# A change to a kernel

A Trainium2 kernel in raw Bass. Each change is traced through the code before it is run; then its result is given, and at the end why.

## The inputs

The reference program's inputs, by name, type and shape:

~~~text
x: float32 [4, 512, 128]
ctx_1024: float32 [4, 32, 128]
mask_BxSxS2_bf1: bool [4, 512, 32]
mask_BxS2_bf1: bool [4, 32]
mask_BxS2_ff1: float32 [4, 32]
L0_xattn_qkv_w: float32 [384, 128]
L0_xattn_qkv_b: float32 [384]
L0_xattn_sa_out_w: float32 [128, 128]
L0_xattn_sa_out_b: float32 [128]
L0_xattn_in_proj_w: float32 [384, 128]
L0_xattn_in_proj_b: float32 [384]
L0_xattn_mha_out_w: float32 [128, 128]
L0_xattn_mha_out_b: float32 [128]
L0_xattn_lin1_w: float32 [512, 128]
L0_xattn_lin1_b: float32 [512]
L0_xattn_lin2_w: float32 [128, 512]
L0_xattn_lin2_b: float32 [128]
L0_xattn_ln1_g: float32 [128]
L0_xattn_ln1_b: float32 [128]
L0_xattn_ln2_g: float32 [128]
L0_xattn_ln2_b: float32 [128]
L0_xattn_ln3_g: float32 [128]
L0_xattn_ln3_b: float32 [128]
L0_ffn_w_switch: float32 [128, 8]
L0_ffn_b_switch: float32 [8]
L0_ffn_w1: float32 [8, 128, 512]
L0_ffn_b1: float32 [8, 512]
L0_ffn_w2: float32 [8, 512, 128]
L0_ffn_b2: float32 [8, 128]
L1_xattn_Wq: float32 [128, 128]
L1_xattn_Wkv: float32 [128, 256]
L1_xattn_Wo: float32 [128, 128]
L1_ffn_slot_query: float32 [1, 16, 128]
L1_ffn_d_Wq: float32 [128, 128]
L1_ffn_d_Wk: float32 [128, 128]
L1_ffn_d_Wv: float32 [128, 128]
L1_ffn_d_Wo: float32 [128, 128]
L1_ffn_d_bq: float32 [128]
L1_ffn_d_bk: float32 [128]
L1_ffn_d_bv: float32 [128]
L1_ffn_d_bo: float32 [128]
L1_ffn_c_Wq: float32 [128, 128]
L1_ffn_c_Wk: float32 [128, 128]
L1_ffn_c_Wv: float32 [128, 128]
L1_ffn_c_Wo: float32 [128, 128]
L1_ffn_c_bq: float32 [128]
L1_ffn_c_bk: float32 [128]
L1_ffn_c_bv: float32 [128]
L1_ffn_c_bo: float32 [128]
L1_ffn_e_ln_g: float32 [16, 128]
L1_ffn_e_ln_b: float32 [16, 128]
L1_ffn_e_W1: float32 [16, 128, 512]
L1_ffn_e_b1: float32 [16, 512]
L1_ffn_e_Wg: float32 [16, 128, 512]
L1_ffn_e_bg: float32 [16, 512]
L1_ffn_e_W2: float32 [16, 512, 128]
L1_ffn_e_b2: float32 [16, 128]
L2_xattn_Wq: float32 [64, 128]
L2_xattn_Wk: float32 [64, 128]
L2_xattn_Wv: float32 [64, 128]
L2_xattn_Wout: float32 [128, 64]
L2_ffn_w_g: float32 [128, 8]
L2_ffn_c_fc: float32 [8, 128, 512]
L2_ffn_c_proj: float32 [8, 512, 128]
L3_xattn_wq: float32 [128, 128]
L3_xattn_bq: float32 [128]
L3_xattn_wk: float32 [128, 128]
L3_xattn_bk: float32 [128]
L3_xattn_wv: float32 [128, 128]
L3_xattn_bv: float32 [128]
L3_xattn_wo: float32 [128, 128]
L3_xattn_bo: float32 [128]
L3_ffn_router_w: float32 [8, 128]
L3_ffn_w1: float32 [8, 128, 256]
L3_ffn_b1: float32 [8, 256]
L3_ffn_w2: float32 [8, 256, 128]
L3_ffn_b2: float32 [8, 128]
~~~

## The kernel

This version passes the check below. Parts that the changes do not touch are left out, as marked.

~~~python
from contextlib import ExitStack
import numpy as np
import concourse.bass as bass
from concourse import mybir
ALU = mybir.AluOpType
ACT = mybir.ActivationFunctionType
AX = mybir.AxisListType
F32 = mybir.dt.float32
BF16 = mybir.dt.bfloat16
F32R = mybir.dt.float32r
U8 = mybir.dt.uint8
U32 = mybir.dt.uint32
P = 128
B = 4
S = 512
D = 128
NK = 32
C = S // P
# ... lines 19 to 22 left out
CAP0 = int(0.5 * B * S / E)
CAP2 = int(2 * 1.25 * B * S / E)
# ... lines 25 to 27 left out
ATT = {
# ... lines 29 to 32 left out
    "L3": dict(H=16, nk=NK, dh=8, scale=8 ** -0.5),
# ... lines 34 to 43 left out
BY_DIM = ("L0", "CB", "L3")
# ... lines 45 to 52 left out
SEQ0 = [("stats", None, "x"), ("scale", "xn"), ("fuse",), ("turn", "xn", D, None, None), ("keys",), ("out", "L0so"),
        ("stats", "out", "r"), ("scale", "xn"), ("turn", "xn", D, "1", "mo"), ("heads",), ("project", "L0q"),
        *attention("L0"),
        ("out", "L0o"),
        ("stats", "out", "r"), ("scale", "xn"), ("turn", "xn", D, "2", "l2"), *[("up", f) for f in range(4)], ("down",),
        ("stats", "out", "r"), ("scale", "x3"), ("gain",), ("stats", "x3", "x"), ("scale", "xn"),
        ("turn", "xn", D, None, None), ("router", "wr0"),
        ("choose", "m0"), ("count", "m0"), ("place", "m0"), ("invert",)]
SEQ1 = [("stats", "m0", "x"), ("scale", "xn"), ("turn", "xn", D, None, None), *folded("L1"),
        ("stats", "out2", "x"), ("scale", "xn"), ("turn", "xn", D, None, "CB"), ("project", "Dk"), ("values",),
        ("dscore", 0), ("dscore", 1), ("dturn", 0), ("dturn", 1), ("daverage",)]
SEQ2 = [("project", "CBq"), *attention("CB"), ("out", "CBo"),
        ("stats", "out", "x"), ("scale", "xn"), ("turn", "xn", D, None, None), *folded("L2"),
        ("stats", "out2", "x"), ("scale", "xs"), ("turn", "xs", D, None, None), ("router", "wr2"),
        ("choose", "m2"), ("count", "m2"), ("place", "m2")]
SEQ3 = [("stats", "m2", "x"), ("scale", "xn"), ("turn", "xn", D, None, "L3"), ("project", "L3q"), *attention("L3"),
        ("out", "L3o"), ("stats", "out", "x"), ("scale", "xn"), ("turn", "xn", D, None, None), ("router", "wr3")]
# ... lines 70 to 75 stand in the diff
WHOLE_TURN = sum(q[0] == "turn" for q in SEQ0 + SEQ1 + SEQ2) - 1
LAST_TURN = sum(q[0] == "turn" for q in SEQ0 + SEQ1 + SEQ2 + SEQ3) - 1
TURNS_TO_SLOTS = sum(q[0] == "turn" for q in SEQ0 + SEQ1)
def wavefront(make, seq):
    stages = [make[name](*how) if name in make else None for name, *how in seq]
    for step in range(len(stages) + B - 1):
        for t in reversed(range(B)):
            if 0 <= step - t < len(stages) and stages[step - t]:
                stages[step - t](t)
SQUARES = [("L0v", 128), ("L0so", 128), ("L0q", 128), ("L0k", 128), ("L0mv", 128), ("L0o", 128),
           ("L0l1", 512), ("L0l2", 512),
# ... lines 87 to 109 left out
def slot_rows(a):
# ... lines 111 to 115 left out
def places(fields):
    at, out = 0, {}
    for name, n in fields:
        out[name] = (at, at + n)
        at += n
    return out, at
# ... lines 122 to 127 left out
def constants():
    out = np.zeros((P, CON_N), np.float32)
    p = np.arange(P)
    out[:, slice(*CON_AT["ident"])] = np.eye(P)
    out[:, slice(*CON_AT["tri"])] = p[:, None] <= p[None, :]
    out[:, slice(*CON_AT["ones"])] = 1.0
    out[:, slice(*CON_AT["first"])] = E - np.arange(E)
    out[:, slice(*CON_AT["pair"])] = np.stack([p[:, None] + 0 * np.arange(B * C), 1 + np.arange(B * C) + 0 * p[:, None]], axis=2).reshape(P, 2 * B * C)
    out[:, slice(*CON_AT["base2"])] = CAP2 * np.arange(E) - 1 - SKIP
    out[:, slice(*CON_AT["tokid"])] = p[:, None] + P * np.arange(B * C)
    out[:, slice(*CON_AT["pos"])] = p[:, None] + P * np.arange(5)
    out[:, slice(*CON_AT["parity"])] = p[:, None] // NK % 2 == np.arange(2)
    out[:, slice(*CON_AT["chunk"])] = (p[:, None] // E) % C == np.arange(C)
    for n in BY_DIM:
        a = ATT[n]
        out[:, slice(*CON_AT[n + "_of"])] = p[:, None] // a["nk"] == np.arange(a["hb"] * a["dh"]) // a["dh"]
        sel = p[:, None] // a["nk"] == np.arange(a["hb"])
        out[:, slice(*CON_AT[n + "_sel"])] = np.where(sel, 1.0, 0.0)
    for n, a in ATT.items():
        out[:, slice(*CON_AT[n + "_dim"])] = (p[:, None] // a["dh"]) == np.arange(a["H"])
    return out
def head_signs():
    out = np.zeros((16, NEG_N), np.float32)
    for n in BY_DIM:
        a = ATT[n]
        of = np.arange(a["R"])[None, :] // a["nk"] == np.arange(a["H"])[:, None]
        out[:a["H"], slice(*NEG_AT[n])] = np.where(of, -1.0, 0.0)
    return out
def build(nc, ins, out):
    ctx = ExitStack()
    with ctx:
        def sb(name, shape, dt=F32):
            return ctx.enter_context(nc.sbuf_tensor(name, shape, dt))
        def under(name, shape, dt=F32R):
            with nc.sbuf_tensor(name, shape, dt) as t:
                return t
        def sem(name):
            return ctx.enter_context(nc.semaphore(name))
# ... lines 166 to 169 left out
        xnR = under("xnR", [P, B, S])
        xn = sb("xn", [P, B * C, D])
        xTR = under("xTR", [P, B, S])
        xT = sb("xT", [P, B, S])
        qTR = under("qTR", [P, B, S])
        qT = sb("qT", [P, B, S])
        bigR = under("bigR", [P, 4, B, S])
        rank_hot = under("rank_hot", [P, B * C, P], BF16)
        big = sb("big", [P, 4, B, S])
        qR = bigR[:, 3, :, :]
        mT = bigR[0:16, 3, :, :]
        sq = sb("sq", [P, SQ_N])
        wout2 = sb("wout2", [64, D])
        col = sb("col", [P, COL_N])
        row = sb("row", [P, ROW_N])
        con = sb("con", [P, CON_N])
        mask_tok = sb("mask_tok", [P, B * C, NK], U8)
        mask2 = sb("mask2", [P, B, NK], U8)
        mask3 = sb("mask3", [P, B, NK])
        mask3c = sb("mask3c", [P, B])
        b2m0 = sb("b2m0", [E, D])
        b2m3 = sb("b2m3", [P, D])
# ... lines 192 to 198 stand in the diff
        lng = sb("lng", [P, D])
        lnb = sb("lnb", [P, D])
        KB, KR, VB = {}, {}, {}
        NL0, NL2 = B * ATT["L0"]["R"], B * NK
        kvR = under("kvR", [P, B, ATT["L3"]["R"]])
        table = under("table", [P, 2 * B * C * E + P], BF16)
# ... lines 205 to 211 stand in the diff
            KB[n] = by_b(kv[:, 0:B * a["R"]])
            KR[n] = by_b(kr[:, 0:B * a["R"]])
            VB[n] = kv[:, NL0:NL0 + B * D].rearrange("p (b w) -> p b w", b=B)
        KR["L3"] = kvR
        KF = {n: sb("kf_" + n, [P, B, ATT[n]["R"]]) for n in ("L1", "L2")}
        VF = {"L1": sb("vf_L1", [P, B, D]), "L2": sb("vf_L2", [P, B, 2 * D])}
        rz = sb("rz", [P, S])
        ring_flat = ring[:, :, :].rearrange("p a b -> p (a b)")
        w3 = moe_w[:, 0:E // 2, :].rearrange("p a (c n) -> p (a c) n", c=2)
        w1_high = {"m2": ring_r[:, :, :].rearrange("p a b -> p (a b)")[:, 0:E * 512].rearrange("p (e n) -> p e n", e=E),
                   "m3": moe_r[:, E // 2:E // 2 + E // 4, :].rearrange("p a (c n) -> p (a c) n", c=4)}
        w1_low = {"m2": moe_r[:, :, 0:512],
                  "m3": moe_r[:, 0:E // 2, :].rearrange("p a (c n) -> p (a c) n", c=2)[:, :, 0:256]}
        VB["L3"] = ring_flat[:, E * 512:E * 512 + B * D].rearrange("p (b w) -> p b w", b=B)
        KB["L3"] = r.rearrange("p (b c) d -> p b (c d)", b=B)
# ... lines 227 to 281 left out
        hTm = xn[:, 0:8, :].rearrange("p a b -> p (a b)")[:, 0:QK * QT]
        uTm = flat[:, 0:4 * QK * QT].rearrange("p (f n) -> p f n", f=4)
        uu, gg, eu, eg, eb1, ebg = (flat[:, 4096 + 512 * j:4608 + 512 * j] for j in range(6))
# ... lines 285 to 293 left out
        row_d = nc.dram_tensor("row0", (B * S, D), F32, kind="Internal").ap()
        tok_d = {"m2": nc.dram_tensor("tok2", (E * CAP2, D + 1), F32, kind="Internal").ap()}
        res_d = {"m0": nc.dram_tensor("res0", (B * S, D), F32, kind="Internal").ap(),
                 "m2": nc.dram_tensor("res2", (2 * B * S, D), F32, kind="Internal").ap()}
        ps = [ctx.enter_context(nc.psum_tensor(f"ps{i}", [P, 512], F32)) for i in range(8)]
        ld_vo = sem("ld_vo")
        ld_w = sem("ld_w")
        ld_w2 = sem("ld_w2")
        ld_c = sem("ld_c")
        ld_r0, ld_r = sem("ld_r0"), sem("ld_r")
        fuse_mm, fused = sem("fuse_mm"), sem("fused")
        ld_s = sem("ld_s")
        ld_m0 = sem("ld_m0")
        ld_m2 = sem("ld_m2")
        ld_m3 = sem("ld_m3")
# ... lines 309 to 315 stand in the diff
        gy_mm, gy_sb = sem("gy_mm"), sem("gy_sb")
        gy_st = [sem("gy_st0"), sem("gy_st1")]
        def tile_sems(name):
# ... lines 319 to 325 stand in the diff
        tok_ready, turned, xT_ready = sem("tok_ready"), sem("turned"), sem("xT_ready")
        qR_ready = sem("qR_ready")
        proj_mm, proj_ready = sem("proj_mm"), sem("proj_ready")
        out_mm = sem("out_mm")
        kv_rep, k_mm, k_sb, v_mm, v_sb, kv_ready = (sem(n) for n in ("kv_rep", "k_mm", "k_sb", "v_mm", "v_sb", "kv_ready"))
        s_mm, s_max = tile_sems("s_mm"), tile_sems("s_max")
        m_turned, mT_ready = sem("m_turned"), sem("mT_ready")
        blk_mm, blk_sb = tile_sems("blk_mm"), tile_sems("blk_sb")
        av_mm = sem("av_mm")
        f_mm, f_sb, f_exp = sem("f_mm"), sem("f_sb"), sem("f_exp")
        z_mm, mixed = sem("z_mm"), sem("mixed")
        h_mm, h_act, y_mm, y_used = sem("h_mm"), sem("h_act"), sem("y_mm"), sem("y_used")
        lg_mm, oh_ready, cum_mm = sem("lg_mm"), sem("oh_ready"), sem("cum_mm")
        gate_e, gate_ep, gate_ready, gT_mm, gT_sb, gb_mm = (sem(n) for n in ("gate_e", "gate_ep", "gate_ready", "gT_mm", "gT_sb", "gb_mm"))
        dq_mm, qblk_ready, dv_mm, dv_sb, da_mm, att_ready = (
            sem(n) for n in ("dq_mm", "qblk_ready", "dv_mm", "dv_sb", "da_mm", "att_ready"))
        dmax, dnorm, dp_mm, dp_sb = (tile_sems(n) for n in ("dmax", "dnorm", "dp_mm", "dp_sb"))
        nm_ready, tok_act = sem("nm_ready"), sem("tok_act")
        kb_ready, kr_ready, b3_in, split = sem("kb_ready"), sem("kr_ready"), sem("b3_in"), sem("split")
# ... lines 345 to 352 stand in the diff
            lo, hi = COL_AT[name]
            return col[:, lo + i:lo + i + (n or 1)]
        def ROW(name):
            return row[:, slice(*ROW_AT[name])]
        def K(name):
            return con[:, slice(*CON_AT[name])]
        ident = K("ident")
        def bc(ap, shape, axes):
            for i in axes:
                ap = ap.unsqueeze(i)
            return ap.to_broadcast(shape)
        units0 = {"m0": 0, "whole": 4 * E, "m2": 4 * E + C * B}
        done0 = {"m0": 0, "whole": E, "m2": E + B}
        cols = lambda c: slice(P * c, P * c + P)
        KV = {"L0": 0, "CB": 1, "L3": 2}
        vf_t = {"L1": rep[:, :, :].rearrange("p b (c h k) -> p b c h k", c=2, h=2),
                "L2": vr[0:64, :, :].rearrange("p b (c k) -> p b c k", c=C)}
        keys_in = V("ctxT", 0, B * NK)
        block = ctx.enter_context(nc.Block())
        def by_expert(ap):
# ... lines 373 to 381 stand in the diff
            a["nb"] = a["cap"] // P
            a["n"] = E - a["whole"]
            a["steps"] = a["cap"] // P
            a["groups"] = a["n"] // a["eg"]
            a["gb"] = a["nb"] * a["eg"]
            a["pieces"] = 1 if a["cap"] <= 512 else 2
            a["N"] = a["cap"] // a["pieces"]
        def soft(name, t):
            return big[:, 0, t, 0:C * ATT[name]["R"]].rearrange("p (c h k) -> p c h k", c=C, h=ATT[name]["H"])
        def probs_T(t, c):
            return big[:, 2:4, t, :].rearrange("p g (c n) -> p g c n", c=C)[:, :, c, :]
        def moe_load(sp, name, w, F, done):
            for e in range(E):
                sp.dma_start(w[:, e, 0:F], ins[name + "w1"][e]).then_inc(done, 16)
                sp.dma_start(w[:, e, F:2 * F].rearrange("p (c n) -> p c n", n=D),
                             ins[name + "w2"][e].rearrange("(c p) n -> p c n", p=P)).then_inc(done, 16)
        whole_low = kr[:, :].rearrange("p (a n) -> p a n", a=2)
        whole_y = xn
        def stores(name, experts):
            before = 0 if name == "m0" else 16 * PLACED["m0"]["nb"] * E // 2
            return before + 16 * PLACED[name]["nb"] * experts
        @block.sync
        def _(sp):
            for t in range(B):
                sp.dma_start(x[:, C * t:C * t + C, :], ins["x"][t].rearrange("(c p) d -> p c d", p=P)).then_inc(ld_x[t], 16)
            sp.dma_start(row[:, 0:ROW_1], ins["row"][:, 0:ROW_1].to_broadcast([P, ROW_1])).then_inc(ld_r0, 16)
            sp.dma_start(sq[:, SQ_AT["L0q"][0]:SQ_AT["L0o"][1]], ins["sq"][:, SQ_AT["L0q"][0]:SQ_AT["L0o"][1]]).then_inc(ld_w, 16)
            sp.dma_start(row[:, ROW_1:], ins["row"][:, ROW_1:].to_broadcast([P, ROW_N - ROW_1])).then_inc(ld_r, 16)
            sp.dma_start(neg_in, ins["neg"]).then_inc(ld_r, 16)
            sp.dma_start(sq[:, SQ_AT["L0o"][1]:], ins["sq"][:, SQ_AT["L0o"][1]:]).then_inc(ld_w2, 16)
            sp.dma_start(wout2[:, :], ins["wout2"]).then_inc(ld_w2, 16)
            moe_load(sp, "m0", moe_w, 512, ld_m0)
            sp.wait_ge(zeroed, 1)
            for name, a in PLACED.items():
                nb = E * a["nb"]
                if name == "m2":
                    sp.dma_start(tok_d[name].rearrange("(p b) d -> p b d", b=nb), bc(zero[:, :], [P, nb, D + 1], [1])).then_inc(cleared, 16)
                nb = a["ranks"] * B * C
                sp.dma_start(res_d[name].rearrange("(p b) d -> p b d", b=nb), bc(zero[:, 0:D], [P, nb, D], [1])).then_inc(cleared, 16)
            sp.dma_start(mask_tok[:, :, :], ins["mask"].rearrange("b (c p) k -> p (b c) k", p=P)).then_inc(ld_s, 16)
            sp.dma_start(mask2[:, :, :], ins["mask2"].to_broadcast([P, B * NK]).rearrange("p (b k) -> p b k", b=B)).then_inc(ld_s, 16)
            sp.dma_start(mask3[:, :, :], ins["mask3"].to_broadcast([P, B * NK]).rearrange("p (b k) -> p b k", b=B)).then_inc(ld_s, 16)
            sp.dma_start(mask3c[:, :], ins["mask3c"]).then_inc(ld_s, 16)
            sp.dma_start(b2m0[:, :], ins["m0b2"]).then_inc(ld_s, 16)
            sp.dma_start(b2m3[:, :], ins["m3b2"]).then_inc(ld_s, 16)
            sp.dma_start(sqrow[:, :], ins["sqrow"]).then_inc(ld_s, 16)
            sp.dma_start(lng[:, :], ins["lng"]).then_inc(ld_s, 16)
            sp.dma_start(lnb[:, :], ins["lnb"]).then_inc(ld_s, 16)
# ... lines 430 to 436 stand in the diff
                        sp.dma_start(w.rearrange("p (c n) -> p c n", c=4),
                                     ins["ew2"][j - 2 * SE].rearrange("(c p) n -> p c n", p=P)).then_inc(ld_e[q % SLOT_BUFS], 16)
            def rows_away():
# ... lines 440 to 446 stand in the diff
                if name == "m2":
                    sp.wait_ge(sent, SENT)
                for g in range(a["groups"] if name == "m2" else 0):
                    if g >= 2:
                        sp.wait_ge(gT_s, g0 + g - 1)
                    rows = slice((a["whole"] + g) * a["gb"] * P, (a["whole"] + g + 1) * a["gb"] * P)
                    sp.dma_start(xg[:, g % 2, 0:a["gb"] * (D + 1)].rearrange("p (b d) -> p b d", d=D + 1),
                                 tok_d[name][rows, :].rearrange("(b p) d -> p b d", p=P)).then_inc(g_ld[g % 2], 16)
                for i in range(2):
                    sp.wait_ge(gy_st[i], stores(name, (a["n"] + 1 - i) // 2))
                for t in range(B):
                    for q in range(a["ranks"]):
                        rows = slice(q * B * S + t * S, q * B * S + (t + 1) * S)
                        sp.dma_start(yg[:, q, C * t:C * t + C, :], res_d[name][rows, :].rearrange("(c p) d -> p c d", p=P)).then_inc(back[t], 16)
            for q in range(RING):
                slot_load(q)
            rows_away()
            placed_traffic("m0", 0)
# ... lines 465 to 472 stand in the diff
            sp.wait_ge(ey_use, EY_ALL)
            moe_load(sp, "m2", moe_w, 512, ld_m2)
            placed_traffic("m2", 1)
# ... lines 476 to 483 stand in the diff
            n = dict(turn=0, proj=0, smax=0, att=0, blk=0, g=0, h=0, normed=0, after_average=0, mix=0)
            source = {"xn": xn, "xs": xs}
            wq = {"L0q": W("L0q"), "Dk": W("Dk"), "CBq": W("CBq"), "L3q": W("L3q")}
            wout = {"L0so": W("L0v"), "L0o": W("L0o"), "CBo": W("CBo"), "L3o": W("L3o")}
            wr = {k: W(k) for k in ("wr0", "wr2", "wr3")}
            def turn(src, width, affine, fold):
                k = n["turn"]
                n["turn"] += 1
                normed = None if n["after_average"] else n["normed"] - 1
                n["after_average"] = 0
# ... lines 494 to 552 left out
            def score(name, u):
# ... lines 554 to 557 left out
                def stage(t):
                    if u == 0:
# ... lines 560 to 562 left out
                        if name == "L3":
# ... lines 564 to 566 left out
                    for i in range(cpu):
                        o = ps[2 * t + u % 2][:, i * R:(i + 1) * R]
                        if name == "L3":
                            mm(o, row0_r[:, :].to_broadcast([P, P]), bc(m3r[:, t, :], [P, H, NK], [1]), start=True, stop=False)
                        last = mm(o, qR[0:PD, t, cols(u * cpu + i)], KR[name][0:PD, t, 0:R], start=name != "L3", stop=True)
# ... lines 572 to 582 left out
            def prob(name, g0):
# ... lines 584 to 588 left out
                def stage(t):
# ... lines 590 to 595 left out
                    for g in range(g0, g0 + m):
                        mine = slice(rows * g, rows * (g + 1))
# ... lines 598 to 634 left out
            def fout(name):
                k = n["turn"] - 1
                def stage(t):
                    pe.wait_ge(xT_ready, 4 * k + t + 1)
                    for i in range(ATT[name]["H"]):
                        for j in range(2):
                            half_ = slice(64 * j, 64 * j + 64)
# ... lines 642 to 690 left out
            def count(name):
                k = 0 if name == "m0" else 1
                def stage(t):
                    pe.wait_ge(oh_ready, 4 * k + t + 1)
                    if name == "m0" and t == 0:
# ... lines 696 to 704 left out
            def invert():
                def stage(t):
# ... lines 707 to 711 left out
                    if t == B - 1:
                        last.then_inc(inv_mm, 1)
# ... lines 714 to 746 left out
            def fold_weights():
# ... lines 748 to 751 left out
                low, high = slice(0, 64), slice(64, P)
# ... lines 753 to 779 left out
            def whole_expert(loaded):
                pe.wait_ge(loaded, 32 * E)
                pe.wait_ge(split, 8)
                def hidden(t):
                    pe.wait_ge(low_ready, t + 1)
                    for f in range(4):
                        if t >= 1:
                            pe.wait_ge(h_act, n["h"] - 3)
                        product(ps[2 + f][:, :], w1_high["m2"][:, 0, cols(f)], w1_low["m2"][:, 0, cols(f)],
# ... lines 789 to 791 left out
                def results(t, units):
# ... lines 793 to 795 left out
                    for c in range(C):
                        for f in range(4):
                            last = mm(ps[6 + t % 2][:, cols(c)], hid[:, t % 2, f, cols(c)], moe_w[:, 0, 512 + P * f:512 + P * f + P],
# ... lines 799 to 805 left out
            def placed(name, k, loaded, bias, prepares):
                a = PLACED[name]
                nb, gb, eg, N = a["nb"], a["gb"], a["eg"], a["N"]
                if name == "m2":
# ... lines 810 to 812 left out
                if name == "m0":
                    mm(ps[2][:, 0:SLOTS], W("Dq"), V("sqT", 0, SLOTS), start=True, stop=True).then_inc(dq_mm, 1)
                    fold_weights()
                if name == "m2":
# ... lines 817 to 819 left out
                if name == "m2":
# ... lines 821 to 824 left out
                if name == "m2":
                    pe.wait_ge(split, 8)
                def turn_group(g):
                    if name == "m2":
                        pe.wait_ge(g_ld[g % 2], 16 * (g // 2 + 1))
                    else:
                        pe.wait_ge(r_ld[g], 16 * gb)
                    if g >= 1:
                        pe.wait_ge(gT_s, g0 + g)
                    for b in range(gb):
                        last = nc.tensor.transpose(ps[b // 4][:, cols(b % 4)], xg[:, g % 2, b * (D + 1):b * (D + 1) + D] if name == "m2" else xg0[:, g * gb + b, :], ident)
                    last.then_inc(gT_m, 1)
                    n["g"] += 1
                def hidden(i):
                    g, e = i // eg, i + a["whole"]
                    pe.wait_ge(gT_s, g0 + g + 1)
                    at = (i % eg) * a["cap"]
                    if name == "m0" and i == 0:
                        pe.wait_ge(qblk_ready, 1)
                    for f in range(4):
                        if name == "m0" and i == 0 and f == 3:
                            pe.wait_ge(f_sb, 2)
                        for j in range(a["pieces"]):
                            u = n["h"] - h0
                            if u >= 4:
                                pe.wait_ge(h_act, n["h"] - 3)
                            tokens = slice(at + j * N, at + (j + 1) * N)
                            if name == "m2":
                                high, low = w1_high[name][:, e, cols(f)], w1_low[name][:, e, cols(f)]
                                product(ps[2 + u % 4][:, 0:N], high, low, xg_high[:, g % 2, tokens], xg_low[:, g % 2, tokens])
                            else:
                                mm(ps[2 + u % 4][:, 0:N], moe_w[:, e, cols(f)], xgT[:, g % 2, tokens],
                                   start=True, stop=True).then_inc(h_mm, 1)
                            n["h"] += 1
                    if i % eg == eg - 1 and g + 2 < a["groups"]:
                        turn_group(g + 2)
                    return n["h"]
                def results(i, units):
                    e = i + a["whole"]
                    pe.wait_ge(h_act, units)
                    for b in range(nb):
                        q = i * nb + b
                        if q >= 2 or name == "m2":
                            pe.wait_ge(gy_sb, done0[name] + q - 1)
                        o = ps[6 + q % 2][:, cols(0)]
                        for f in range(4):
                            last = mm(o, hid[:, i % 2, f, cols(b)], moe_w[:, e, 512 + P * f:512 + P * f + P],
                                      start=f == 0, stop=f == 3 and bias is None)
                        if bias is not None:
# ... lines 874 to 884 stand in the diff
                    units = nxt
                if name == "m0":
                    fold_values()
            def mixture(w, F, loaded, bias):
                FC = F // P
                pe.wait_ge(oh_ready, 2 * B + 2)
                pe.wait_ge(split, 16)
                def hidden(i):
                    e, t = divmod(i, B)
                    if e == 0:
                        pe.wait_ge(x_low, t + 1)
# ... lines 896 to 916 left out
                for t in range(B):
                    if t >= 2:
                        pe.wait_ge(y_used, t - 1)
                    mine = slice(C * E * t, C * E * (t + 1))
                    mm(ps[7 - t % 2][:, :], gateT[mine, :], bias[mine, :, :].rearrange("p c d -> p (c d)"),
                       start=True, stop=True).then_inc(gb_mm, 1)
                for i in range(E * B):
                    outputs(i, units[i])
                    if i + B < E * B:
                        units.append(hidden(i + B))
            def slot_experts():
                pe.wait_ge(att_ready, B)
                mm(ps[0][:, 0:D], attT[:, :], W("Do"), start=True, stop=True).then_inc(slot_mm, 1)
                pe.wait_ge(slot_rows, 1)
                nc.tensor.transpose(ps[1][:, 0:P], hrow, ident).then_inc(slot_mm, 1)
                pe.wait_ge(slot_rows, 2)
                def unit(j):
# ... lines 934 to 940 stand in the diff
                    e = 4 * k + j
                    last = mm(ps[3 + gated][quad(j), :], hTm[:, quad(e)], unit(i), start=k == 0, stop=k == QK - 1)
                    if i == 2 * SE - 1:
                        last.then_inc(slot_mm, 1)
                    elif i % 3 == 2:
                        last.then_inc(ey_use, 1)
                pe.wait_ge(slot_rows, 3)
                for f in range(4):
                    last = nc.tensor.transpose(ps[6][:, cols(f)], uu[:, cols(f)], ident)
                last.then_inc(slot_mm, 1)
                pe.wait_ge(slot_rows, 4)
                for k in range(QK):
# ... lines 953 to 957 left out
                    last.then_inc(ey_use, 1)
                pe.wait_ge(slot_rows, 5)
                nc.tensor.transpose(ps[7][:, 0:P], orow[:, :], ident).then_inc(slot_mm, 1)
                pe.wait_ge(slot_rows, 6)
                prepare("CB", oT[:, :, :].rearrange("p b s -> p (b s)"))
            wavefront(make, SEQ0)
            placed("m0", 0, ld_m0, b2m0, [])
# ... lines 965 to 969 left out
            placed("m2", 1, ld_m2, None, ["L3"])
# ... lines 971 to 975 left out
        def _(act):
# ... lines 977 to 1003 left out
            def prob(name, g0):
# ... lines 1005 to 1008 left out
                def stage(t):
                    if name == "L3":
                        act.wait_ge(masks, 1)
                    bias = m3c[:, t:t + 1] if name == "L3" else 0.0
# ... lines 1013 to 1048 left out
            def scale(where):
# ... lines 1050 to 1052 left out
                dst = {"xn": xn, "xs": xs, "x3": xn}[where]
# ... lines 1054 to 1059 left out
            def round_keys(name):
                a = ATT[name]
                act.wait_ge(kb_ready, KV[name] + 1)
                A(KR[name][0:a["PD"], :, :], KB[name][0:a["PD"], :, :], ACT.Identity).then_inc(kr_ready, 1)
            def heads():
                def stage(t):
                    if t == B - 1:
                        round_keys("L0")
# ... lines 1068 to 1076 left out
                    act.wait_ge(xT_ready, 4 * WHOLE_TURN + t + 1)
                    A(qTR[:, t, :], xT[:, t, :], ACT.Identity).then_inc(x_high, 1)
            def whole_expert(fn):
                for t in range(B):
                    if t >= 2:
                        act.wait_ge(gy_mm, done0["whole"] + t - 1)
                    for f in range(4):
                        act.wait_ge(h_mm, n["h"] + 1)
                        A(hid[:, t % 2, f, 0:S], ps[2 + f][:, :], fn).then_inc(h_act, 1)
                        n["h"] += 1
            def placed(name, k, fn, bias):
# ... lines 1088 to 1097 stand in the diff
                            act.wait_ge(h_mm, n["h"] + 1)
                            A(hid[:, i % 2, f, j * a["N"]:(j + 1) * a["N"]], ps[2 + u % 4][:, 0:a["N"]], fn,
                              bias=V(bias, e * 4 + f) if bias else 0.0).then_inc(h_act, 1)
                            n["h"] += 1
            def mixture(F, fn, bias):
                FC = F // P
                for i in range(E * B):
                    e, t = divmod(i, B)
                    if i == B:
                        act.wait_ge(gT_mm, 1)
                        A(gateT, ps[6][:, 0:P], ACT.Identity).then_inc(gT_sb, 1)
# ... lines 1109 to 1115 left out
            act.dma_start(con[:, :], ins["con"]).then_inc(ld_c, 16)
            act.dma_start(sq[:, 0:SQ_AT["L0so"][1]], ins["sq"][:, 0:SQ_AT["L0so"][1]]).then_inc(ld_vo, 16)
            act.dma_start(col[:, :], ins["col"]).then_inc(ld_c, 16)
# ... lines 1119 to 1122 left out
            placed("m0", 0, ACT.Relu, "m0b1")
            wavefront(make, SEQ1)
            act.wait_ge(e_h, 1)
            A(eu, uu, ACT.Silu).then_inc(e_silu, 1)
            act.wait_ge(e_h, 2)
            A(eg, gg, ACT.Silu).then_inc(e_silu, 1)
            round_keys("CB")
# ... lines 1130 to 1133 left out
            placed("m2", 1, ACT.Gelu, None)
# ... lines 1135 to 1138 left out
        def _(dve):
# ... lines 1140 to 1146 left out
            def chunks(t):
                return slice(C * t, C * t + C)
            def stats(added, dst):
# ... lines 1150 to 1154 left out
                def stage(t):
# ... lines 1156 to 1165 left out
                    elif added == "out2":
                        dve.wait_ge(out_mm, 4 * out_k + t + 1)
                        for j in range(2):
                            mine = slice(C * t + 2 * j, C * t + 2 * j + 2)
                            i = v.tensor_tensor(d[:, mine, :], d[:, mine, :], ps[2 * t + j][:, 0:2 * D].rearrange("p (c d) -> p c d", c=2), ALU.add)
                        link(i)
                    elif added == "x3":
                        dve.wait_ge(x3_gain, t + 1)
                        dve.wait_ge(b3_in, t + 1)
                        link(v.tensor_tensor(x[:, tt, :], x[:, tt, :], xn[:, tt, :], ALU.add))
# ... lines 1176 to 1186 left out
            def scale(where):
                k = n["norm"]
                src = r if (where == "xn" and k in (2, 3)) or where == "x3" else x
                dst = {"xn": xn, "xs": xs, "x3": xn}[where]
# ... lines 1191 to 1246 left out
            def mix(name):
                att, k = n["att"] - 1, n["mix"]
                n["mix"] += 1
                def stage(t):
# ... lines 1251 to 1253 left out
                    link(v.reciprocal(rz[:, :], ps[2 * t + 1][:, :]))
                    dve.wait_ge(av_mm, 4 * att + t + 1)
                    v.tensor_tensor(xT[:, t, :], ps[2 * t][:, :], rz[:, :], ALU.mult).then_inc(mixed, 1)
# ... lines 1257 to 1318 left out
            def place(name):
                k = 0 if name == "m0" else 1
                def stage(t):
                    dve.wait_ge(cum_mm, 4 * k + t + 1)
                    counted = ps[2 * t][:, 0:C * E].rearrange("p (c e) -> p c e", e=E)
                    if name == "m2":
# ... lines 1325 to 1333 left out
            def rows_of():
                dve.wait_ge(inv_mm, 1)
                link(v.tensor_copy(found, ps[1][:, 0:2 * E]))
                link(v.scalar_tensor_tensor(out=found[:, 0:E], in0=found[:, E:], scalar=float(P), in1=found[:, 0:E], op0=ALU.mult, op1=ALU.add))
                v.tensor_scalar(rows_at[:, :], found[:, 0:E], -float(P), 0.0, ALU.add, ALU.max).then_inc(rows_ready, 1)
                link(v.tensor_scalar(found[:, E:], found[:, 0:E], float(P), SKIP, ALU.is_lt, ALU.mult))
                v.scalar_tensor_tensor(out=dest[:, 0:E], in0=found[:, 0:E], scalar=-float(P), in1=found[:, E:], op0=ALU.add,
                                       op1=ALU.add).then_inc(rows_ready, 1)
            def prepared(name):
# ... lines 1343 to 1349 left out
                b = {"L0": "L0bk", "L3": "L3bk", "CB": "CBbk"}.get(name)
# ... lines 1351 to 1358 left out
                b = {"L0": "L0mvb", "L3": "L3vb", "CB": "CBvb"}.get(name)
# ... lines 1360 to 1415 left out
            def set_masks():
# ... lines 1417 to 1423 left out
                v.tensor_scalar(m3r[:, :, :], mask3[:, :, :], -1.0, 1e4 / ATT["L3"]["scale"], ALU.add, ALU.mult).then_inc(masks, 1)
# ... lines 1425 to 1437 left out
            def evacuate(name, k):
                a = PLACED[name]
                nb_, gb_, eg = a["nb"], a["gb"], a["eg"]
                g0 = 0 if name == "m0" else PLACED["m0"]["groups"]
                def group(g):
# ... lines 1443 to 1445 left out
                    for j in range(0, gb_, 4):
                        m = min(4, gb_ - j)
                        piece = slice(j * P, (j + m) * P)
                        if name == "m2":
# ... lines 1450 to 1454 left out
                    if name == "m2":
                        number = xg[:, g % 2, 0:gb_ * (D + 1)].rearrange("p (b d) -> p b d", d=D + 1)[:, :, D]
                        at = 40 + (a["whole"] + g) * gb_
                        link(v.tensor_scalar(dest_f[:, g % 2, :], K("pos"), first_n[:, g + 1:g + 2], float(B * S), ALU.is_ge, ALU.mult))
                        i = v.tensor_tensor(dest[:, at:at + gb_], dest_f[:, g % 2, :], number, ALU.add)
# ... lines 1460 to 1462 left out
                for i_ in range(a["n"]):
# ... lines 1464 to 1466 left out
                    if name == "m2":
# ... lines 1468 to 1471 left out
                    if name == "m0":
                        for c in range(2 * i_, 2 * i_ + 2):
                            i = v.scalar_tensor_tensor(out=x[:, c, :], in0=xn[:, c, :], scalar=drop[:, c:c + 1], in1=x[:, c, :],
# ... lines 1475 to 1482 left out
            def fetched(name, t):
                ranks = PLACED[name]["ranks"]
                dve.wait_ge(back[t], 16 * (1 if name == "m0" else 3))
# ... lines 1486 to 1502 left out
                                                      scalar=gate[:, C * t + c, e:e + 1], in1=x[:, C * t + c, :],
                                                      op0=ALU.mult, op1=ALU.add)
                    last.then_inc(y_used, 1)
            wavefront(make, SEQ0)
            rows_of()
            fold_keys()
            slot_queries()
            v.tensor_scalar(drop[:, :], rank[:, :], float(CAP0), None, ALU.is_gt)
            v.tensor_scalar(wgt[:, 0:nb], rank[:, :], float(CAP0), None, ALU.is_le)
            folded_keys()
# ... lines 1513 to 1519 stand in the diff
            link(v.tensor_tensor(orow[:, :], orow[:, :], sqrow[:, :], ALU.add))
            link(v.bn_stats(st[:, 0, :], orow[:, :]))
            v.bn_aggr(mv[:, 0, :], st[:, 0, :]).then_inc(o_var, 1)
            dve.wait_ge(o_rstd, 1)
            link(v.tensor_scalar(hrow, orow[:, :], mv[:, 0, 0:1], rstd[:, 0:1], ALU.subtract, ALU.mult))
            link(v.tensor_tensor(hrow, hrow, lng[:, :], ALU.mult))
            v.tensor_tensor(hrow, hrow, lnb[:, :], ALU.add).then_inc(slot_rows, 1)
            dve.wait_ge(slot_mm, 2)
# ... lines 1528 to 1534 stand in the diff
            v.tensor_tensor(uu, eu, eg, ALU.mult).then_inc(slot_rows, 1)
            dve.wait_ge(slot_mm, 4)
            dve.wait_ge(slot_zero, 2)
            for f in range(4):
                i = v.tensor_copy(by_expert(uTm[:, f, :]), slot_cols(ps[6][:, cols(f)], "k j b")[:, 0:QK, :, :])
            i.then_inc(slot_rows, 1)
            dve.wait_ge(ey_use, EY_ALL)
            link(v.tensor_tensor(orow[:, :], orow[:, :], ps[5][:, 0:D], ALU.add))
            v.tensor_tensor(orow[:, :], orow[:, :], eb2[:, :], ALU.add).then_inc(slot_rows, 1)
            dve.wait_ge(slot_mm, 5)
            v.tensor_copy(oT[:, :, :].rearrange("p b (k j) -> p b k j", j=4),
                          slot_cols(ps[7][:, 0:P], "b k j")[:, :, 0:QK, :]).then_inc(slot_rows, 1)
# ... lines 1547 to 1550 left out
            first_largest(lg2[:, :, :], oh[:, nb:2 * nb, :], slice(0, nb))
# ... lines 1552 to 1556 left out
            places(ps[2][:, E:(nb + 1) * E].rearrange("p (c e) -> p c e", e=E), slice(nb, 2 * nb), CAP2, "base2")
# ... lines 1558 to 1563 left out
            for k in range(2):
                kk = slice(nb * k, nb * (k + 1))
# ... lines 1566 to 1573 left out
            prepared("L3")
            evacuate("m2", 1)
            v.tensor_tensor(b2_blocks, bc(b2m3[:, :], [P, C, D], [1]), bc(K("chunk"), [P, C, D], [2]), ALU.mult)
            wavefront(make, SEQ3)
            first_largest(lg[:, :, :], oh[:, 0:nb, :], slice(0, nb))
# ... lines 1579 to 1581 left out
            first_largest(lg2[:, :, :], oh[:, nb:2 * nb, :], slice(0, nb))
# ... lines 1583 to 1597 left out
        def _(pool):
# ... lines 1599 to 1606 left out
            def rstd_of(rows, t, width, done):
                tt = slice(C * t, C * t + width)
                link(g_.tensor_scalar(rstd[0:rows, tt], mv[0:rows, tt, 1], EPS, None, ALU.add))
                g_.tensor_tensor(rstd[0:rows, tt], rstd[0:rows, tt], half[0:rows, 0:width], ALU.pow).then_inc(done, 1)
            def stats(added, dst):
                n["norm"] += 1
                k = n["norm"]
                def stage(t):
                    pool.wait_ge(var_ready[t], k)
                    tt = slice(C * t, C * t + C)
# ... lines 1617 to 1624 left out
            def turn(src, width, affine, fold):
# ... lines 1626 to 1630 left out
                def stage(t):
                    pool.wait_ge(tok_ready, 4 * k + t + 1)
                    pool.wait_ge(tok_act, 4 * normed + t + 1)
                    tt = slice(C * t, C * t + C)
                    over = lambda ap: bc(ap, [P, C, D], [1])
                    if fold in ("mo", "l2"):
# ... lines 1637 to 1639 left out
                        link(g_.tensor_tensor(r[:, tt, :], xn[:, tt, :], over(ROW("g" + affine)), ALU.mult))
# ... lines 1641 to 1648 left out
            def gain():
                k = n["scale"] - 1
                def stage(t):
                    pool.wait_ge(x3_dve, t + 1)
                    pool.wait_ge(tok_act, 4 * k + t + 1)
                    tt = slice(C * t, C * t + C)
                    g_.tensor_tensor(xn[:, tt, :], xn[:, tt, :], bc(ROW("g3"), [P, C, D], [1]), ALU.mult).then_inc(x3_gain, 1)
                return stage
            def up(f):
# ... lines 1658 to 1661 left out
                def stage(t):
                    tt = slice(C * t, C * t + C)
                    g_.tensor_tensor(x[:, tt, :], x[:, tt, :], bc(ROW("b3"), [P, C, D], [1]), ALU.add).then_inc(b3_in, 1)
                return stage
            def maxima(name):
                if name not in ("CB", "L3"):
                    return None
                mix, w, width, loaded = ("m2", moe_w, 512, ld_m2) if name == "CB" else ("m3", w3, 256, ld_m3)
# ... lines 1670 to 1680 left out
                def stage(t):
                    pool.wait_ge(x_high, B + t + 1)
                    g_.tensor_tensor(xnR[:, t, :], xT[:, t, :], qTR[:, t, :].bitcast(F32), ALU.subtract).then_inc(x_low, 1)
                return stage
            def choose(name):
                def stage(t):
                    pool.wait_ge(oh_ready, t + 1)
                    tt = slice(C * t, C * t + C)
                    g_.tensor_tensor(named[:, tt, :, :], bc(oh[:, tt, :], [P, C, 2, E], [2]),
                                     bc(K("pair")[:, 2 * C * t:2 * C * t + 2 * C].rearrange("p (c j) -> p c j", j=2), [P, C, 2, E], [3]),
                                     ALU.mult).then_inc(named_ready, 1)
# ... lines 1692 to 1698 stand in the diff
                                          oob_is_err=False).then_inc(r_ld[e // 2], 16)
                pool.wait_ge(rows_ready, 2)
                pool.wait_ge(cleared, 48)
            def send(name, j):
                g_.indirect_dma_start(out=tok_d[name], out_offset=bass.IndirectOffsetOnAxis(ap=to_slot[:, j:j + 1], axis=0),
                                      in_=xs[:, j % (B * C), :], in_offset=None, bounds_check=E * PLACED[name]["cap"] - 1,
                                      oob_is_err=False).then_inc(sent, 16)
            def place(name):
                k = 0 if name == "m0" else 1
                if name == "m0":
                    return None
# ... lines 1710 to 1755 left out
            def deliver(name, seen):
                a = PLACED[name]
                for i in range(a["n"]):
                    for b in range(a["nb"]):
                        pool.wait_ge(gy_sb, done0[name] + i * a["nb"] + b + 1)
                        at = (40 if seen else 0) + (i + a["whole"]) * a["nb"] + b
                        g_.indirect_dma_start(out=res_d[name], out_offset=bass.IndirectOffsetOnAxis(ap=dest[:, at:at + 1], axis=0),
                                              in_=ysb[:, i % 2, cols(b)], in_offset=None, bounds_check=a["ranks"] * B * S - 1,
# ... lines 1764 to 1773 left out
            deliver("m0", 0)
            wavefront(make, SEQ1)
            pool.wait_ge(turned, 4 * TURNS_TO_SLOTS)
            g_.memset(hTm[:, :], 0.0).then_inc(slot_zero, 1)
            pool.wait_ge(o_var, 1)
            rstd_of(P, 0, 1, o_rstd)
            pool.wait_ge(slot_rows, 1)
            g_.memset(uTm[:, :, :], 0.0).then_inc(slot_zero, 1)
            pool.wait_ge(slot_rows, 6)
            repeat("CB", oT[:, :, :])
            by_heads("CB")
            repeat("L3", heads_in)
            wavefront(make, SEQ2)
            pool.wait_ge(idx_ready, 2 * B + 1)
            for j in range(B * C, 2 * B * C):
                send("m2", j)
            pool.wait_ge(sent, SENT)
            by_heads("L3")
            deliver("m2", 1)
            wavefront(make, SEQ3)
def kernel(**inputs):
# ... lines 1795 to 1833 left out
    given = {
# ... lines 1835 to 1842 left out
        "eb1": slot_rows(i["L1_ffn_e_b1"]), "ebg": slot_rows(i["L1_ffn_e_bg"]), "eb2": slot_rows(i["L1_ffn_e_b2"]),
        "sqrow": slot_rows(i["L1_ffn_slot_query"][0]), "lng": slot_rows(i["L1_ffn_e_ln_g"]), "lnb": slot_rows(i["L1_ffn_e_ln_b"]),
# ... lines 1845 to 1849 left out
    arrays, ins = {}, {}
    for name, a in given.items():
        a = np.ascontiguousarray(a)
        arrays[f"in_{name}"] = a
        ins[name] = nc.dram_tensor(f"in_{name}", a.shape, mybir.dt.from_np(a.dtype), kind="ExternalInput").ap()
    out = nc.dram_tensor("out_x", (B, S, D), F32, kind="ExternalOutput").ap()
    build(nc, ins, out)
    got = _run(nc, [arrays], core_ids=[0])
    return got.results[0]["out_x"]
~~~

## The check

Each version is built for the chip and then run in the instruction-level simulator with its race detector on. The run must end, and the outputs must be finite and agree with the reference within bounds. A version can fail by a data race, a semaphore race, a deadlock, NaN or inf, wrong values, a read of memory that it has not written, or a refusal by the build. The simulator fills memory that was never written with NaN and refuses most reads of bytes that still belong to an earlier tile.

## Change 1, to the kernel above

~~~diff
--- before.py
+++ after.py
@@ -70,6 +70,7 @@
 NORM_X3 = 4
 ACT_SHARE = 2
 BUSY = 14
+EB_IN = 16 * (B + 2)
 SENT = 16 * (2 * B * C + 2)
 ROW_TURN = sum(q[0] == "turn" for q in SEQ0) - 1
 ROW_SCALE = sum(q[0] == "scale" for q in SEQ0) - 1
@@ -192,7 +193,7 @@
         moe_r = under("moe_r", [P, E, 1024])
         moe_w = sb("moe_w", [P, E, 1024])
         RING = 5
-        SLOT_BUFS = 10
+        SLOT_BUFS = 12
         ring_r = under("ring_r", [P, RING, 3 * 512])
         ring = sb("ring", [P, RING, 3 * 512])
         sqrow = sb("sqrow", [P, D])
@@ -205,7 +206,8 @@
         named = table[:, 0:2 * B * C * E].rearrange("p (c j e) -> p c j e", c=B * C, j=2)
         ranks = table[:, 2 * B * C * E:]
         kv = sb("kv", [P, NL0 + B * D])
-        kr = sb("kr", [P, NL0], F32R)
+        kr = under("kr", [P, NL0])
+        kr_w = sb("kr_w", [P, NL0])
         by_b = lambda ap: ap.rearrange("p (b r) -> p b r", b=B)
         for n in ("L0", "CB"):
             a = ATT[n]
@@ -309,7 +311,7 @@
         ld_e = [sem(f"ld_e{i}") for i in range(SLOT_BUFS)]
         zeroed, cleared = sem("zeroed"), sem("cleared")
         idx_ready, sent = sem("idx_ready"), sem("sent")
-        named_ready, inv_mm, rows_ready, rows_out = sem("named_ready"), sem("inv_mm"), sem("rows_ready"), sem("rows_out")
+        named_ready, inv_mm, rows_ready, rows_eb_out = sem("named_ready"), sem("inv_mm"), sem("rows_ready"), sem("rows_eb_out")
         r_ld = [sent, sem("r_ld1"), sem("r_ld2"), sem("r_ld3")]
         g_ld = [sem("g_ld0"), sem("g_ld1")]
         gT_m, gT_s = sem("gT_m"), sem("gT_s")
@@ -319,7 +321,6 @@
             return [sem(f"{name}{t}") for t in range(B)]
         ld_x = tile_sems("ld_x")
         back = tile_sems("back")
-        stored = sem("stored")
         dve_chain, pool_chain = sem("dve_chain"), sem("pool_chain")
         negs, masks, minus_half, res_ready = sem("negs"), sem("masks"), sem("minus_half"), sem("res_ready")
         var_ready, rstd_ready = tile_sems("var_ready"), tile_sems("rstd_ready")
@@ -345,8 +346,8 @@
         x_high, x_low, low_ready = sem("x_high"), sem("x_low"), sem("low_ready")
         x3_dve, x3_gain = sem("x3_dve"), sem("x3_gain")
         o_var, o_rstd = sem("o_var"), sem("o_rstd")
-        slot_mm, slot_rows, slot_zero, e_h, e_silu, ey_use, ld_eb = (
-            sem(n) for n in ("slot_mm", "slot_rows", "slot_zero", "e_h", "e_silu", "ey_use", "ld_eb"))
+        slot_mm, slot_rows, slot_zero, e_h, e_silu, ey_use = (
+            sem(n) for n in ("slot_mm", "slot_rows", "slot_zero", "e_h", "e_silu", "ey_use"))
         def W(name):
             return sq[:, slice(*SQ_AT[name])]
         def V(name, i=0, n=None):
@@ -373,9 +374,15 @@
             return ap.rearrange("p (k m) -> p k m", m=QT)[:, :, 0:P].rearrange("p k (j c) -> p k j c", c=32)[:, :, :, 0:B]
         def slot_cols(ap, order):
             return ap.rearrange(f"p (j k b) -> p {order}", j=4, b=B)
-        def slot_w(q):
-            i = q % SLOT_BUFS
-            return ring[:, i, :] if i < RING else moe_w[:, :, :].rearrange("p a b -> p (a b)")[:, 1536 * (i - RING):1536 * (i - RING + 1)]
+        def slot_unit(j):
+            i, at = j // 3 % SLOT_BUFS, slice(512 * (j % 3), 512 * (j % 3) + 512)
+            if i < RING:
+                return ring[:, i, at]
+            if i < 2 * RING:
+                return moe_w[:, :, :].rearrange("p a b -> p (a b)")[:, 1536 * (i - RING):1536 * (i - RING + 1)][:, at]
+            if i == 2 * RING:
+                return kv[:, at]
+            return kr_w[:, at] if j % 3 < 2 else rz[:, :]
         EY_ALL = 2 * SE // 3 + QK
         PLACED = {"m0": dict(cap=CAP0, eg=2, ranks=1, whole=0), "m2": dict(cap=CAP2, eg=1, ranks=2, whole=1)}
         for a in PLACED.values():
@@ -430,7 +437,7 @@
             sp.dma_start(eb2[:, :], ins["eb2"]).then_inc(ld_s, 16)
             def slot_load(q):
                 for j in range(3 * q, 3 * q + 3):
-                    w = slot_w(q)[:, 512 * (j % 3):512 * (j % 3) + 512]
+                    w = slot_unit(j)
                     if j < 2 * SE:
                         sp.dma_start(w, ins[("ew1", "ewg")[j // 4 % 2]][4 * (j // 8) + j % 4]).then_inc(ld_e[q % SLOT_BUFS], 16)
                     else:
@@ -440,7 +447,7 @@
                 for t in range(B):
                     sp.wait_ge(tok_ready, 4 * ROW_TURN + t + 1)
                     sp.wait_ge(tok_act, 4 * ROW_SCALE + t + 1)
-                    sp.dma_start(row_d[t * S:(t + 1) * S, :].rearrange("(c p) d -> p c d", p=P), xn[:, C * t:C * t + C, :]).then_inc(rows_out, 16)
+                    sp.dma_start(row_d[t * S:(t + 1) * S, :].rearrange("(c p) d -> p c d", p=P), xn[:, C * t:C * t + C, :]).then_inc(rows_eb_out, 16)
             def placed_traffic(name, k):
                 a = PLACED[name]
                 g0 = PLACED["m0"]["groups"]
@@ -465,8 +472,8 @@
             for q in range(RING, SLOT_BUFS):
                 slot_load(q)
             sp.wait_ge(att_ready, B)
-            sp.dma_start(eb1, ins["eb1"]).then_inc(ld_eb, 16)
-            sp.dma_start(ebg, ins["ebg"]).then_inc(ld_eb, 16)
+            sp.dma_start(eb1, ins["eb1"]).then_inc(rows_eb_out, 16)
+            sp.dma_start(ebg, ins["ebg"]).then_inc(rows_eb_out, 16)
             for q in range(SLOT_BUFS, SE):
                 sp.wait_ge(ey_use, q - SLOT_BUFS + 1)
                 slot_load(q)
@@ -476,8 +483,8 @@
             moe_load(sp, "m3", w3, 256, ld_m3)
             for t in range(B):
                 sp.wait_ge(y_used, E * B + t + 1)
-                sp.dma_start(out[t].rearrange("(c p) d -> p c d", p=P), x[:, C * t:C * t + C, :]).then_inc(stored, 16)
-            sp.wait_ge(stored, 16 * B)
+                sp.dma_start(out[t].rearrange("(c p) d -> p c d", p=P), x[:, C * t:C * t + C, :]).then_inc(rows_eb_out, 16)
+            sp.wait_ge(rows_eb_out, EB_IN + 16 * B)
         @block.tensor
         def _(pe):
             mm = nc.tensor.matmul
@@ -874,11 +881,8 @@
                             last = mm(o, ident[0:E, e:e + 1].to_broadcast([E, P]), bias[:, :], start=False, stop=True)
                         last.then_inc(gy_mm, 1)
                 turn_group(0)
-                if name == "m2":
-                    turn_group(1)
                 units = hidden(0)
-                if name == "m0":
-                    turn_group(1)
+                turn_group(1)
                 for i in range(a["n"]):
                     nxt = hidden(i + 1) if i + 1 < a["n"] else None
                     results(i, units)
@@ -934,7 +938,7 @@
                     q = j // 3
                     if j % 3 == 0:
                         pe.wait_ge(ld_e[q % SLOT_BUFS], 48 * (q // SLOT_BUFS + 1))
-                    return slot_w(q)[:, 512 * (j % 3):512 * (j % 3) + 512]
+                    return slot_unit(j)
                 quad = lambda j: slice(32 * j, 32 * j + 32)
                 for i in range(2 * SE):
                     k, gated, j = i // 8, i // 4 % 2, i % 4
@@ -1088,10 +1092,10 @@
                 a = PLACED[name]
                 for i in range(a["n"]):
                     e = i + a["whole"]
+                    if name == "m2" and i == 2:
+                        round_keys("L3")
                     if i >= 2 or name == "m2":
                         act.wait_ge(gy_mm, done0[name] + (a["steps"] * (i - 1) if i else -1))
-                    if name == "m2" and i == 1:
-                        round_keys("L3")
                     for f in range(4):
                         for j in range(a["pieces"]):
                             u = n["h"] - units0[name]
@@ -1513,7 +1517,7 @@
             evacuate("m0", 0)
             folded_values()
             set_masks()
-            dve.wait_ge(rows_out, 16 * B)
+            dve.wait_ge(rows_eb_out, 16 * B)
             wavefront(make, SEQ1)
             dve.wait_ge(slot_mm, 1)
             link(v.tensor_tensor(orow[:, :], ps[0][:, 0:D], ROW("Dob"), ALU.add))
@@ -1528,7 +1532,7 @@
             dve.wait_ge(slot_zero, 1)
             v.tensor_copy(by_expert(hTm), slot_cols(ps[1][:, 0:P], "k j b")[:, 0:QK, :, :]).then_inc(slot_rows, 1)
             dve.wait_ge(slot_mm, 3)
-            dve.wait_ge(ld_eb, 16 * 2)
+            dve.wait_ge(rows_eb_out, EB_IN)
             v.tensor_tensor(uu, ps[3][:, :], eb1, ALU.add).then_inc(e_h, 1)
             v.tensor_tensor(gg, ps[4][:, :], ebg, ALU.add).then_inc(e_h, 1)
             dve.wait_ge(e_silu, 2)
@@ -1692,7 +1696,7 @@
                 return stage if name == "m0" else None
             def gather():
                 pool.wait_ge(rows_ready, 1)
-                pool.wait_ge(rows_out, 16 * B)
+                pool.wait_ge(rows_eb_out, 16 * B)
                 for e in range(E):
                     g_.indirect_dma_start(out=xg0[:, e, :], out_offset=None, in_=row_d,
                                           in_offset=bass.IndirectOffsetOnAxis(ap=rows_at[:, e:e + 1], axis=0), bounds_check=B * S - 1,
~~~

### Trace

1. Hunks in order.
   - EB_IN = 16*(B+2) = 96 is new.
   - SLOT_BUFS goes from 10 to 12, so list `ld_e` has 12 semaphores.
   - `kr` becomes an `under` view, with `kr_w` (F32) allocated on the same bytes.
   - `rows_out`, `ld_eb` and `stored` merge into `rows_eb_out`.
   - `slot_w` becomes `slot_unit`, which adds `kv`, `kr_w` and `rz` as slots 10 and 11. `slot_load` and PE `unit` both use it.
   - PE `placed` now runs `turn_group(0)`, `hidden(0)`, `turn_group(1)` for m2 as well as m0.
   - ACT `round_keys("L3")` moves from i == 1 after the gy_mm wait to i == 2 before it.
   - The DVE and Pool waits are renamed, and ld_eb's becomes EB_IN.

2. Semaphore total. Three old ones become one, so two are freed, and `ld_e` gains two. The number is unchanged.

3. Merged counts. The four `rows_away` DMAs bring `rows_eb_out` to 64. eb1 and ebg bring it to 96 = EB_IN, and the four stores of `out` bring it to 160 = EB_IN + 16*B. The Trainium skill's DMA page warns that a shared semaphore can be filled by a later DMA's early increments. Can eb1 help meet the wait for 64?
   - Sync issues eb1 after `placed_traffic("m0", 0)`, which waits for `gy_st`.
   - Those stores come from Pool's `deliver("m0", 0)`, and Pool's `gather` waits for 64 first.
   - All four row DMAs have therefore landed before eb1 is issued.
   - DVE's wait for 64 comes before its SEQ1, and the printed lines put eb1 after `sp.wait_ge(att_ready, B)`. The producer of att_ready is left out, but 64 is in any case complete from the rows alone.

   For 96, the out stores wait for `y_used` at the very end, long after DVE has passed EB_IN. No mixed wait is found.

4. Sizes of the new slots. `slot_unit` needs 1536 floats of `kv` and 1024 of `kr_w`. `kv` is NL0 + 512 wide and `kr_w` is NL0 wide, so NL0 must be at least 1024. The ATT line for L0 is left out. `whole_low` splits `kr` into two pieces for the whole expert's 512 tokens, which agrees with NL0 = 1024. `rz` is [P, 512], one unit. SBUF does not grow, because `kr_w` takes the place `kr` had.

5. Lifetime of the new slots. Slots 10 and 11 are first loaded in `for q in range(RING, SLOT_BUFS)`, after the `gy_st` waits. L0's use of `kv`, `kr` and `rz` lies in SEQ0. PE and DVE both passed SEQ0 before the m0 experts, whose results feed gy_sb and then gy_st. The next known writes are Pool's `by_heads("CB")` to `kv`, ACT's `round_keys("CB")` to `kr` and CB's `mix` to `rz`. Those follow PE `prepare("CB")`, which PE issues after reading every slot unit. Whether any folded-L1 stage uses `rz` is in left-out lines, so that remains unproved.

6. Refill. Slot q waits for `ey_use >= q - 12 + 1`. At q = 12 this is 1, and PE increments `ey_use` at i = 2, after units 0 to 2, which are exactly slot 0. At q = 13 it is 2, reached at i = 5, which is slot 1. Unit 36 waits for `ld_e[0] >= 96`, the second set of three DMAs. `slot_unit(36)` gives 36//3 % 12 = 0, the same buffer as the load. This is consistent on both sides.

7. ACT move. `round_keys("L3")` waits for `kb_ready >= 3`, which Pool should reach in `by_heads("L3")`, printed before `deliver("m2", 1)`. Its destination is `kvR`. Waiting there at i == 2 asks nothing of the later experts, so no cycle comes from it.

8. PE order for m0. With eg = 2, `hidden(0)` has i % eg = 0, which differs from 1, so it turns nothing. `turn_group(1)` follows, and `hidden(1)` then calls `turn_group(2)`. The order is 0, 1, 2, 3, as before.

9. PE order for m2. eg = 1 and whole = 1. m0's `r_ld` has four groups of two, so E = 8, m2 has n = 7 and groups = 7, and g0 = 4. `turn_group(0)` waits for `g_ld[0] >= 16`, transposes and increments `gT_m`. DVE evacuates group 0 and `gT_s` becomes 5. `hidden(0)` waits for `gT_s >= g0 + 0 + 1 = 5`, which is met, and issues its matmuls. What does its tail do now? `if i % eg == eg - 1 and g + 2 < a["groups"]: turn_group(g + 2)` evaluates 0 % 1 == 0 and 2 < 7, so `turn_group(2)` is called inside `hidden(0)`, before the moved `turn_group(1)`.

10. Following `turn_group(2)`. First comes `pe.wait_ge(g_ld[0], 16 * 2)` = 32. Sync loads group 2 after `gT_s >= g0 + 2 - 1 = 5`, which is met, so the 32 arrives. Next, `if g >= 1: pe.wait_ge(gT_s, g0 + g)` needs `gT_s >= 6`, meaning two m2 groups evacuated. PE has issued only one m2 turn, so `gT_m` has had only one m2 increment. `turn_group(1)`, the turn that should be second, stands behind this wait in PE's stream.

11. Can anything else bring `gT_s` to 6? DVE's `group(g)` waits are left out, but PE's `hidden` counts one increment per group (g0 + g + 1), and so does Sync's load (g0 + g - 1). DVE's evacuation of a second group needs a second transpose from PE. PE waits for DVE and DVE waits for PE. In the old order `turn_group(1)` came before `hidden(0)`, so `gT_s` could reach 6.

12. Hidden-unit counters. ACT can finish the units of m2's i = 0, and Sync proceeds to load group 3 only at gT_s >= 6, so it stops too. None of them increments `gT_s`, so the cycle stays closed.

13. Weighing. The merged semaphore and the enlarged ring hold on the printed lines, with only unseen uses of `rz` or `kv` in SEQ1 left open. The m2 transposition order is wrong on every schedule: PE would stand at `gT_s >= 6` while only 5 is reachable. The forecast is a deadlock in the m2 placed experts, with no value finished wrongly before it on the printed lines.

Verdict before the run: it deadlocks (chance of passing: 3 in 100).

### Result

The version deadlocked.

~~~text
DeadlockException: Deadlock detected!
simulate(): machine quiescent with 30 timeline(s) still parked — deadlock:
  core 0 I-1734: parked on SemWait { wait: SyncWait { sync_type: semaphore, id: 138, ant_name: Some("gT_s"), wait_mode: sem_ge_imm, wait_value: Some(6), wait_reg: None }, receive_overhead_ns: 29 }
  core 0 I-188: parked on SemWait { wait: SyncWait { sync_type: semaphore, id: 138, ant_name: Some("gT_s"), wait_mode: sem_ge_imm, wait_value: Some(6), wait_reg: None }, receive_overhead_ns: 0 }
  core 0 I-3492: parked on SemWait { wait: SyncWait { sync_type: semaphore, id: 202, ant_name: Some("h_mm"), wait_mode: sem_ge_imm, wait_value: Some(57), wait_reg: None }, receive_overhead_ns: 8 }
[cut]
~~~

## Trying a fix

Steps 9 to 11 found it: the `gT_s` wait for 6 is `g0 + g` in `turn_group(2)`, and Sync's group-3 load has the same count. `h_mm` 57 is ACT at m2's second expert, 48 + 8 + 1. The list is cut. m2 needs `turn_group(1)` before `hidden(0)`.

~~~diff
--- before.py
+++ after.py
@@ -882,6 +882,9 @@
                         last.then_inc(gy_mm, 1)
                 turn_group(0)
+                if name == "m2":
+                    turn_group(1)
                 units = hidden(0)
-                turn_group(1)
+                if name == "m0":
+                    turn_group(1)
                 for i in range(a["n"]):
                     nxt = hidden(i + 1) if i + 1 < a["n"] else None
~~~

With m2 turning groups 0 and 1 first, `gT_s` can reach 6 before `turn_group(2)` waits for it, and later groups follow in ascending order. m0 keeps its order, and no count or buffer changes. The remaining risk is a fault hidden behind the deadlock: ACT's moved `round_keys("L3")` at i == 2, or the final `rows_eb_out` wait for 160. Both look sound on the printed lines, so a pass is expected. Chance of passing: 88 in 100.

The patched version passed the check.

The run confirms that with groups 0 and 1 turned before `hidden(0)`, the check passes with the new slots, the merged semaphore and the moved `round_keys("L3")` in place; it was not run on a chip. The patch cures the fault but gives up one hunk of the change: m2's first hidden matmuls ahead of group 1's turn. By the code, a call between those matmuls and the tail of `hidden` would keep that.

## Why change 1 failed

The rule is that PE has to issue the turns in ascending group order, since each turn from group 1 on waits for the evacuation of all earlier groups. For m2 the old `turn_group(1)` before `hidden(0)` gave that order. m0 was never affected, because with `eg=2` its `hidden(0)` turns nothing. The cycle is in the program's own semaphores, so by the code a chip would hang too; not run.

The trace in hindsight. The forecast was right. Steps 9 to 11 decided it, and step 12 also holds: Sync and ACT stop as well, and neither can break the cycle. Step 4 leaned on left-out lines for NL0, and step 11 on DVE's unseen `group(g)` waits; the message supports the latter. Step 5 left open whether folded-L1 stages use `rz`. The patched version keeps the new slots and the merged `rows_eb_out`, so no such fault showed in the simulator; chip behaviour there is not run.

To carry over. When a prefetch call is moved past a function that itself prefetches further ahead, list the resulting call order for each group size, and check each call's semaphore threshold against the increments that calls already issued can produce.
